# A change to a kernel

A Trainium2 kernel in raw Bass. Each change is traced through the code before it is run; then its result is given, and at the end why.

## The inputs

From the reference program:

~~~python
kernel_name = 'mk_prb_d1_jaxref_r4_0d889c'
_drawn_inputs = setup_inputs
def setup_inputs(seed: int=0):
    np.random.seed(seed)
    _w = jnp.asarray
    def _L0_attn_setup():
        import jax, jax.numpy as jnp
        import numpy as np
        B, S, E, H = (2, 512, 512, 16)
        NOPE, ROPE, VD = (128, 64, 128)
        QH = NOPE + ROPE
        LORA = 128
        ROPE_THETA = 10000.0
        EPS = 1e-06
        def _rope(xp, cos, sin):
            d2 = xp.shape[-1] // 2
            x1, x2 = (xp[..., :d2], xp[..., d2:])
            return jnp.concatenate([x1 * cos - x2 * sin, x2 * cos + x1 * sin], axis=-1)
        key = jax.random.key(seed)
        ks = jax.random.split(key, 5)
        sd = lambda n: 1.0 / np.sqrt(n)
        return {'x': jax.random.normal(ks[0], (B, S, E), jnp.float32), 'wq': jax.random.normal(ks[1], (E, H * QH), jnp.float32) * sd(E), 'wkv_a': jax.random.normal(ks[2], (E, LORA + ROPE), jnp.float32) * sd(E), 'wkv_b': jax.random.normal(ks[3], (LORA, H * (NOPE + VD)), jnp.float32) * sd(LORA), 'wo': jax.random.normal(ks[4], (H * VD, E), jnp.float32) * sd(H * VD), 'kv_norm_scale': jnp.ones((LORA,), jnp.float32)}
    _L0_attn_in = _L0_attn_setup()
    def _L0_ffn_setup():
        import math
        import jax, jax.numpy as jnp
        import numpy as np
        DIM = 512
        RANK = 8
        B, T = (4, 1024)
        def _orthogonal(key, n):
            a = jax.random.normal(key, (n, n), dtype=jnp.float32)
            q, r = jnp.linalg.qr(a)
            q = q * jnp.sign(jnp.diagonal(r))[None, :]
            return q
        key = jax.random.key(seed)
        kx, kf = jax.random.split(key)
        x = jax.random.normal(kx, (B, T, DIM), dtype=jnp.float32)
        fkeys = jax.random.split(kf, RANK)
        factors = jnp.stack([_orthogonal(fkeys[r], DIM) * (r + 1) ** (-0.5) for r in range(RANK)])
        bias = jnp.zeros((DIM,), dtype=jnp.float32)
        return {'x': x, 'factors': factors, 'bias': bias}
    _L0_ffn_in = _L0_ffn_setup()
    _d = {'L0_attn_x': _L0_attn_in['x'], 'L0_attn_wq': _L0_attn_in['wq'], 'L0_attn_wkv_a': _L0_attn_in['wkv_a'], 'L0_attn_wkv_b': _L0_attn_in['wkv_b'], 'L0_attn_wo': _L0_attn_in['wo'], 'L0_attn_kv_norm_scale': _L0_attn_in['kv_norm_scale'], 'L0_ffn_factors': _L0_ffn_in['factors'], 'L0_ffn_bias': _L0_ffn_in['bias']}
    _x0 = _d['L0_attn_x']
    _d['L0_attn_x'] = jax.random.normal(jax.random.fold_in(jax.random.key(seed), 1), (1, 2048, 512), dtype=_x0.dtype)
    del _x0
    return _d
def setup_inputs(seed=0):
    import zlib
    import numpy as np
    out = dict(_drawn_inputs(seed))
    spreads = {'L0_attn_kv_norm_scale': (1.0, 0.2), 'L0_ffn_bias': (0.0, 0.1)}
    factors = {}
    for name, (base, spread) in spreads.items():
        noise = np.random.default_rng([zlib.crc32(name.encode()), seed]).standard_normal(out[name].shape)
        drawn = base * np.exp(spread * noise) if base else spread * noise
        out[name] = jnp.asarray(drawn.astype(out[name].dtype))
    for name, factor in factors.items():
        out[name] = (out[name] * factor).astype(out[name].dtype)
    return out
~~~

## The kernel

This version passes the check below. Parts that the changes do not touch are left out, as marked.

~~~python
import itertools
from contextlib import ExitStack
import numpy as np
import concourse.bass as bass
from concourse import mybir
F32, F32R = mybir.dt.float32, mybir.dt.float32r
F16, BF16 = mybir.dt.float16, mybir.dt.bfloat16
ALU = mybir.AluOpType
ACT = mybir.ActivationFunctionType
AX_X = mybir.AxisListType.X
P = 128
S, E, H = 2048, 512, 16
NOPE, ROPE, VD, LORA, RANK = 128, 64, 128, 128, 8
QH, HALF = NOPE + ROPE, ROPE // 2
CH = 512
NT, NC, KE, QT = S // P, S // CH, E // P, CH // P
# ... lines 17 to 26 left out
ORDER = (3, 2, 1, 0)
NU = NC * H
PAIRS = tuple(QT * c // 2 + n for c in (ORDER[0],) + tuple(range(NC - 1)) for n in range(QT // 2))
FFN = tuple(QT * c + t for c in ORDER for t in range(QT))
FFN_UNITS = (H - 4,) + tuple(k * H + 5 for k in range(1, NC))
ADDS = NF - KE
SQUARED = 1 + ADDS // QT
HC = CH // 2
# ... lines 35 to 41 left out
def done(engine, step, g):
    order = STEPS[engine]
    if 2 * g > (NC - 1) * H or 2 * g == (NC - 1) * H and engine == "v_m":
# ... lines 45 to 48 left out
def block_slots(g):
# ... lines 50 to 52 left out
    if i >= (NC - 1) * H:
        at.update({"m3": (i, 0), "c12": (i, 0)})
    if i > (NC - 1) * H:
# ... lines 56 to 61 left out
def parts_at(i):
    if i == NU - 1:
        return i - 2, 2
    return i - 1, 2 if i == H else 1 if i <= (NC - 1) * H or i % 2 == 0 else 0
# ... lines 66 to 81 left out
def chunk(i):
    return ORDER[i // H]
# ... lines 84 to 87 left out
def pieces(c, r):
    w = [CH] * c + [(r + 1) * P]
    if c and r == 0:
        w[c - 1:] = [CH - P, 2 * P]
# ... lines 92 to 95 left out
def piece(i, r, p):
    return FIRST[i] + r * (chunk(i) + 1) + p
# ... lines 98 to 110 left out
def rows_done(R):
    i, r = divmod(R, QT)
    return piece(i, r, chunk(i)) + 1
# ... lines 114 to 122 left out
def fills(i, r):
# ... lines 124 to 132 left out
    if r == 0:
        if 1 <= i < H - 1:
            out.append(("q", i + 1))
        if H <= i <= (NC - 1) * H - 2 and i % 2 == 0:
# ... lines 137 to 145 left out
    if i == NU - 1 and r == 3:
        out.append(("pv", (i - 2, range(QT * (chunk(i - 2) + 1)))))
        out += [("out", (i - 3) * QT + t) for t in range(QT // 2, QT)]
        out += [("last", row) for row in LAST_ROWS]
# ... lines 150 to 163 left out
    if r == 1:
# ... lines 165 to 170 left out
        if H <= i <= (NC - 1) * H or i == NU - 2:
            out.append(("den", i - 1))
        if i + 1 <= (NC - 1) * H and parts_at(i + 1) == (i, r):
# ... lines 174 to 178 left out
    for e in range(2, NU, 2):
        if e <= H and (i, r) == pe_at(e):
            out += [("pe", e), ("rot", e), ("turn", e)]
        if H < e <= (NC - 1) * H and (i, r) == (e - 2, 0):
            out.append(("rot", e))
        if H < e <= (NC - 1) * H and (i, r) == (e - 2, 2):
            out.append(("turn", e))
        if e > (NC - 1) * H and (i, r) == (e - 2, 3):
            out += [("den", i - 1)] * (i > (NC - 1) * H) + [("pe", e), ("rot", e)]
        if e > (NC - 1) * H and (i, r) == (e - 1, 0):
# ... lines 189 to 191 left out
    if r == 3 and i % 2 and (NC - 1) * H < i < NU - 2:
        out.append(("den", i - 1))
    for e in ((i + 1, i + 2) if i >= (NC - 1) * H else ()):
        if (NC - 1) * H < e < NU and parts_at(e) == (i, r):
# ... lines 196 to 221 left out
    for k in range(1, NC):
# ... lines 223 to 234 left out
    for k in range(1, NC):
# ... lines 236 to 240 left out
LAST_HEADS = tuple(range(NU - 3, NU))
# ... lines 242 to 246 left out
def bank_order():
# ... lines 248 to 265 left out
    bank, before, last, held = {}, {}, {}, {}
    def take(key, b):
        bank[key], before[key], last[b] = b, last.get(b), key
# ... lines 269 to 289 left out
    return pre, bank, before
def build(nc, x, wq, wkv_a, wkv_b, wo, kvs, factors, bias, rope_t, rope_n, out):
    ctx = ExitStack()
    with ctx:
# ... lines 294 to 301 left out
        xT = sb("xT", [P, 2, KE, CH], F16)
        acc = sb("acc", [P, 2, QT, E], F32)
        st = sb("st", [P, NST, QT, 2, P], F16)
        ex = sb("ex", [P, NEX, CH], F32)
# ... lines 306 to 317 left out
        sqr = sb("sqr", [P, KE * CH], BF16)
# ... lines 319 to 333 left out
        tab = sb("tab", [P, 2, CH], F32)
        rot = sb("rot", [P, 2, CH], F32)
        junk = sb("junk", [P, CH], BF16)
        ktmp = sb("ktmp", [P, 4, 2, 2, HALF], F32)
        gm = sb("gm", [P, 4, NC], F32)
        rm = sb("rm", [P, 4], F32)
        nm = sb("nm", [P, 4], F32)
        ssum = sb("ssum", [P, 2, QT, NC], F32)
        tsum = sb("tsum", [P, 2, QT], F32)
        rden = sb("rden", [P, 2, QT], F32)
        ident = sb("ident", [P, P], F32)
        cmask = sb("cmask", [P, CH], BF16)
# ... lines 346 to 352 left out
        ps = ctx.enter_context(nc.psum_tensor("ps", [P, 8, CH], F32))
        q = sb("q", [P, 2, 3, CH], F16)
# ... lines 355 to 359 left out
        oT = sb("oT", [P, 2, 2, CH], F16)
# ... lines 361 to 363 left out
        with nc.sbuf_tensor("early", [P, 2, 4, 2, KE, CH], F16) as region:
            early = [region[:, 0, 0, :, :, :], region[:, 0, 1, :, :, :], region[:, 1, 3, :, :, :]]
        pT = sb("pT", [P, 2, 2 * NT, CH], F16)
# ... lines 367 to 383 left out
        last_wV = [pT[:, 0, 2 * NT - 8 + 2 * n:2 * NT - 6 + 2 * n, :] for n in range(len(LAST_HEADS))]
# ... lines 385 to 388 left out
        biasb = kept[:, CH:CH + E]
        latent_w = wa[:, :, :, :].rearrange("p a k n -> p (a k n)").bitcast(F32)
        turned_q = latent_w[:, 0:CH]
        wV_d = nc.dram_tensor("w_vo", [H, P, 2, E], F16).ap()
        wP_d = nc.dram_tensor("w_pe", [H // 2, P, 2, E], F16).ap()
        xT_d = nc.dram_tensor("x_t", [NC - 1, P, 2 * KE, CH], F16).ap()
        names = [
            "p_tq", "p_tkv", "p_wabs", "p_wvo", "p_xt", "p_kva", "p_kT", "p_ffn", "p_pe", "p_q", "p_out",
# ... lines 397 to 399 left out
            "a_q", "a_parts", "a_o", "a_exp", "a_pH",
# ... lines 401 to 405 left out
            "v_rm", "v_nm", "v_ffn", "v_den", "v_o", "v_out", "v_max",
            "g_zero", "g_const", "g_xn", "g_sk", "g_sv", "g_fac", "g_bias", "g_rot", "g_parts", "g_pL", "g_kk", "g_vH", "g_vL",
            "d_wq0", "d_wq1", "d_wo", "d_wp", "d_wk0", "d_wk1", "d_wk2", "d_wk3", "d_wv0", "d_wv1", "d_scl", "d_tab", "d_x0", "d_xb", "d_x1", "d_x2", "d_x3", "d_x4", "d_x5", "d_x6", "d_x7", "d_w", "d_wa", "d_bias",
            "d_ropen", "d_f0", "d_f1", "d_xTs", "d_acc", "d_xT", "d_out",
# ... lines 410 to 415 left out
        def bank(key):
            return ps[:, bank_of[key], :]
        def norm_sums(kind, n):
            if (kind, n) in bank_of:
                return bank((kind, n))[:, 0:4]
            return ps[:, OB, {"nrm": slice(0, 4), "nv": slice(4, 6), "nf": slice(8, 12)}[kind]]
        def by4(ap):
            return ap.rearrange("p (k n) -> p k n", k=KE)
        def latent_bank(p2):
            return ps[:, p2 % SBANKS, 0:2 * QH].rearrange("p (t n) -> p t n", t=2)
        def x_part(c, hl):
            return (xT if c == ORDER[0] else early[c])[:, hl, :, :]
        def plain(k, a):
            return tokens[k % 2][:, a, :, :]
        def token_block(k, a, kh, n):
            return plain(k, a)[:, 2 * kh:2 * kh + 2, n * HC:(n + 1) * HC]
        def weight_block(w, a):
            return wS[:, 2 * a + w if w < S2 else 2 * w + a, :]
        def summed(k, n, a):
            return token_sums[k % 2][n - 1][:, a, :, :]
        def weights_f(m, h, n):
            if m == 0:
                return (kept[:, n * HC:(n + 1) * HC] if h == 0 else (kept[:, 12 * P:14 * P], latent_w[:, CH:CH + HC])[n])
            return (kf, wf)[h][:, n * HC:(n + 1) * HC]
        def rotary(i):
            return rot[:, 0, :] if i < 2 else turned_q
        def two(ap):
            return ap.rearrange("p (k n) -> p k n", k=2)
        def token_count(k, n):
            return 10 * (k - 1) + (3, 5, 8, 10)[n - 1]
        def sum_part(m, n):
            return (S2, S4, S3, S1)[n], weights_f(m, 0 if n < 2 else 1, n % 2)
        snap = {"m1": kf[:, 0:HC], "m6": kf[:, HC:CH], "m5": wf[:, 0:HC]}
        def q_half(i, a, n):
            return q[:, i % 2, a, n * HC:(n + 1) * HC]
        def x_tile(t, hl):
            return x_part(t // QT, hl)[:, :, (t % QT) * P:(t % QT + 1) * P]
        def x_in(t):
            c = t // QT
            if c in ORDER[:2]:
                return acc[:, ORDER.index(c), t % QT, :]
            return acc_st[:, c, t % QT, :]
        def residual(t):
            return acc[:, ORDER.index(t // QT) % 2, t % QT, :]
        def s_bank(n):
            return ps[:, score_bank(n), :]
        def values_bank(i):
            return ps[:, OB, :] if i < NU - 1 else s_bank(piece(i, 0, 0))
        def stage(n, keys):
# ... lines 465 to 470 stand in the diff
            turned = pT[:, i % 2, 0:2 * keys // P, r * P:(r + 1) * P].rearrange("p (t a) n -> p a t n", a=2)
            b = s_bank(piece(i, QT - 1 - r, 0))
            return n, keys // P, b, b[:, 0:keys].rearrange("p (t n) -> p t n", n=P), turned
        def pair(i):
            return i % H // 2
        def kv_cols(m):
            return slice(0 if m < H else P, 2 * P if m >= 3 else P)
        block = ctx.enter_context(nc.Block())
        @block.tensor
        def _(e):
            def three(o, a, b, first=True, last=True, more=False):
                e.matmul(o, a[0], b[0], start=first, stop=False, skip_group_check=more)
                e.matmul(o, a[0], b[1], start=False, stop=False, skip_group_check=more)
                return e.matmul(o, a[1], b[0], start=False, stop=last, skip_group_check=more)
            def count(key):
                return key[1] // 2 + 1 if key[0] in ("pe", "nrm") else key[1] + 1
            def left(key):
                user = used_before[key]
                if user and user[0] == "s":
                    e.wait_ge(z["a_exp"], user[1] + 1)
                elif user and user[0] in LAST_READ:
                    e.wait_ge(z["v_m"], done("v_m", LAST_READ[user[0]], user[1]))
                elif user:
                    e.wait_ge(z["v_" + user[0]], count(user))
                    if user[0] == "wabs" and user[1] >= len(KEPT):
                        e.wait_ge(z["a_wf"], user[1] - len(KEPT) + 1)
            def free_bank(key):
                left(key)
                return bank(key)
            def outputs_bank_left():
                last = [k for k in pre_uses if bank_of[k] == OB][-1]
                e.wait_ge(z["v_" + last[0]], count(last))
            def wq_transpose(h):
                b = free_bank(("tq", h))
                e.wait_ge(z[f"d_wq{h % 2}"], 16 * (h // 2 + 1))
                for k4 in range(KE):
                    ins = e.transpose(b[:, k4 * P:(k4 + 1) * P], wsq[:, h % 2, k4, :], ident[:, :])
                ins.then_inc(z["p_tq"], 1)
            def kv_transpose(m):
                b = free_bank(("tkv", m))
                if m < H:
                    e.wait_ge(z["g_sk"], m // 2 + 1)
                    ins = e.transpose(b[:, 0:P], wsk[:, m % 4, :], ident[:, :])
                if m >= 3:
# ... lines 515 to 517 left out
            def norm(key, ready, columns):
                if key in bank_of:
                    free_bank(key)
                elif key == ("nv", 0):
                    e.wait_ge(z["a_exp"], 1 + max(n for n in range(FIRST[1]) if score_bank(n) == OB))
# ... lines 523 to 528 left out
            def w_abs(h):
# ... lines 530 to 532 left out
                for k4 in range(KE):
                    cols = slice(k4 * P, (k4 + 1) * P)
                    ins = three(b[:, cols], [wX[:, a, cols] for a in range(2)], [wKV[:, a, 0:P] for a in range(2)])
                ins.then_inc(z["p_wabs"], 1)
            def w_vo(h):
# ... lines 538 to 540 left out
                three(b, [wKV[:, a, P:2 * P] for a in range(2)], [wV[:, h % 2, a, :] for a in range(2)]).then_inc(
# ... lines 542 to 551 left out
            def latent_product(t):
# ... lines 553 to 558 left out
                for k4 in range(KE):
                    ins = three(latent_bank(t // 2)[:, t % 2, :], [x_tile(tile(t), a)[:, k4, :] for a in range(2)],
# ... lines 561 to 571 left out
            def ffn(n):
# ... lines 573 to 576 left out
                for k4 in range(KE):
                    x4 = [plain(n // QT, a)[:, k4, (t % QT) * P:(t % QT + 1) * P] for a in range(2)]
                    ins = three(b, x4, [ff[:, a, k4, :] for a in range(2)], k4 == 0, k4 == KE - 1)
                ins.then_inc(z["p_ffn"], 1)
            def q_latent(i):
                b = free_bank(("q", i))
                e.wait_ge(z["v_wabs"], i + 1)
                for k4 in range(KE):
                    ins = three(b, [wA[:, i % 2, a, k4 * P:(k4 + 1) * P] for a in range(2)],
                                [xT[:, a, k4, :] for a in range(2)], k4 == 0, k4 == KE - 1)
                ins.then_inc(z["p_q"], 1)
            def blocks(kind, o, w, b, first):
                for n in range(2):
                    ins = three(o[:, 0:HC], [weight_block(w, a)[:, n * P:(n + 1) * P] for a in range(2)],
                                [b[a][:, n, :] for a in range(2)], first and n == 0, n == 1, kind not in ("m1", "m2", "m7"))
                ins.then_inc(z["p_m"], 1)
            def q_blocks(kind, g):
# ... lines 594 to 603 left out
                elif kind == "m6":
# ... lines 605 to 608 left out
                    blocks("m6", bank(("m1", g)), S2, [summed(k, 2, a) for a in range(2)], False)
                elif kind == "m5":
                    e.wait_ge(z["a_m"], done("a_m", "m6", g))
                    blocks("m5", bank(("m1", g)), S1, [summed(k, 1, a) for a in range(2)], False)
                elif kind == "m3":
                    e.wait_ge(z["a_m"], done("a_m", "m5", g))
                    blocks("m3", bank(("m1", g)), S4, [token_block(k, a, 1, 1) for a in range(2)], False)
# ... lines 616 to 621 left out
                elif kind == "m4":
# ... lines 623 to 625 left out
                    blocks("m4", bank(("m7", g)), A22, [summed(k, 4, a) for a in range(2)], False)
            def q_rope(i):
# ... lines 628 to 634 left out
                for k4 in range(KE):
                    ins = three(b, [wP[:, a, k4 * P:(k4 + 1) * P] for a in range(2)],
                                [plain(i // H, a)[:, k4, :] for a in range(2)], k4 == 0, k4 == KE - 1)
                ins.then_inc(z["p_pe"], 1)
            def scores(i, r, p):
                n = piece(i, r, p)
                k0, keys = pieces(chunk(i), r)[p]
                b = s_bank(n)[:, 0:keys]
# ... lines 643 to 645 left out
                elif n > SBANKS:
                    e.wait_ge(z["a_exp"], bank_before(n) + 1)
# ... lines 648 to 652 left out
                if i == 0 and r == 0 and p < NC - 1:
# ... lines 654 to 661 left out
                e.matmul(b, q[:, i % 2, 1, qs], kTh[:, ks], start=False, stop=False)
                if r == 0 and p == 0:
                    e.wait_ge(z["g_parts"], 2 * i + 2)
                e.matmul(b, q[:, i % 2, 2, qs], kRh[:, ks], start=False, stop=False)
                e.matmul(b, q[:, i % 2, 2, qs], kRl[:, ks], start=False, stop=True).then_inc(z["p_s"], 1)
            def values(i, part):
                c = chunk(i)
                tiles = QT * (c + 1)
                if part.start == 0 and 0 < i < NU - 1:
                    e.wait_ge(z["v_o"], i)
                elif part.start == 0 and i == 0:
                    e.wait_ge(z["g_vL"], NP)
                if part.start == 0 and i < H:
                    e.wait_ge(z["v_nv"], i + 1)
                    e.wait_ge(z["v_nrm"], min(i + 3, H) // 2 + (i + 3 < H))
                    if i == SQUARED:
                        e.wait_ge(z["v_nf"], 1)
                for j in part:
                    n0 = max(0, j - QT * c) * P
                    for r in range(n0 // P, QT):
                        for p, (k0, keys) in enumerate(pieces(c, r)):
                            if k0 <= j * P < k0 + keys and (j * P == k0 or j == part.start):
                                if (i, r) in LAST_ROWS:
                                    e.wait_ge(z["v_last"], LAST_ROWS.index((i, r)) + 1)
                                else:
                                    e.wait_ge(*landed(piece(i, r, p)))
                    ins = three(values_bank(i)[:, n0:], [vH[:, j, :], vL[:, j, :]],
                                [pT[:, i % 2, 2 * j + a, n0:] for a in range(2)], j == 0, j == tiles - 1)
                if part.stop == tiles:
                    ins.then_inc(z["p_pv"], 1)
            def last_turned(i, r):
                n, tiles, b, _, _ = last_row(i, r)
                e.wait_ge(z["a_exp"], n + 1)
                for t in range(tiles):
                    ins = e.transpose(b[:, t * P:(t + 1) * P], ex[:, n % NEX, t * P:(t + 1) * P], ident[:, :])
                ins.then_inc(z["p_last"], 1)
            def head_output(n):
                i, t = divmod(n, QT)
                b = free_bank(("out", n))
                e.wait_ge(z["v_o"], i + 1)
                if i < H:
                    e.wait_ge(z["v_wvo"], i + 1)
                else:
                    if i in LAST_HEADS:
# ... lines 706 to 711 stand in the diff
            def fill(kind, n):
                if kind == "q":
                    q_latent(n)
                elif kind in ("m1", "m2", "m6", "m5", "m3", "m7", "m4"):
                    q_blocks(kind, n)
                elif kind == "pe":
                    q_rope(n)
                elif kind == "pv":
                    values(*n)
                elif kind == "last":
                    last_turned(*n)
                elif kind == "out":
                    head_output(n)
                elif kind == "wvo":
                    w_vo(n)
                elif kind == "tq":
                    wq_transpose(n)
                elif kind == "tkv":
                    kv_transpose(n)
                elif kind == "wabs":
                    w_abs(n)
                elif kind == "ffn":
                    ffn(n)
                elif kind == "nrm":
                    norm((kind, n), ("a_sqp", "a_sq0", "a_sq1", "a_r8"), nrm[:, :])
                elif kind == "nv":
                    norm((kind, n), ("a_sqv", "a_sqo"), nv[:, :])
                elif kind == "nf":
                    e.wait_ge(z["a_sqf"], KE)
                    norm((kind, n), (), nrf[:, :])
            e.wait_ge(z["g_const"], 1)
            for t in range(NT + 8):
                if t < NT:
                    transpose_x(t)
                if t == 1:
                    norm(("na", 0), ("a_sqa",), nra[:, :])
                if 0 <= t - 2 < NT:
                    latent_product(t - 2)
                if t % 2 == 0 and 0 <= t - 8 < NT:
                    keys(t // 2 - 4)
                if t == 7:
                    norm(("nrm", 0), ("a_sqp", "a_sq0", "a_sq1", "a_r8"), nrm[:, :])
                if t == 11:
                    wq_transpose(0)
# ... lines 756 to 773 left out
        def _(e):
# ... lines 775 to 808 left out
            def keys(p2):
                b = bank(("kT", p2))
# ... lines 811 to 814 left out
            def transpose_x(t):
                e.wait_ge(z["p_xt"], t + 1)
                e.activation(x_tile(tile(t), 0), by4(bank(("xt", t))), ACT.Copy).then_inc(z["a_xt"], 1)
# ... lines 818 to 852 left out
            def w_o(h):
                e.wait_ge(z["d_wo"], 16 * (h + 1))
                if h >= 2:
                    e.wait_ge(z["p_out"], (h - 1) * QT)
# ... lines 857 to 870 left out
            def q_latent(i):
                e.wait_ge(z["p_q"], i + 1)
                e.activation(q[:, i % 2, 0, :], bank(("q", i)), ACT.Copy, scale=BACK).then_inc(z["a_q"], 1)
            def weights_kept(h):
# ... lines 875 to 878 left out
                e.activation((kf, wf)[h % 2][:, 0:E], bank(("wabs", h)), ACT.Copy, scale=1.0 / WS).then_inc(z["a_wf"], 1)
# ... lines 880 to 892 left out
            def snapshot(kind, g):
# ... lines 894 to 899 left out
                e.activation(snap[kind], bank(("m1", g))[:, 0:HC], ACT.Copy, scale=BACK).then_inc(z["a_m"], 1)
            def block_high(kind, g):
                i = 2 * g
                if kind == "c12":
                    e.wait_ge(z["p_m"], done("p_m", "m3", g))
                    e.activation(q_half(i, 0, 1), bank(("m1", g))[:, 0:HC], ACT.Copy, scale=BACK).then_inc(z["a_m"], 1)
# ... lines 906 to 916 left out
            def exps(i, r, p):
                n = piece(i, r, p)
# ... lines 919 to 925 left out
                e.activation(ex[:, n % NEX, 0:keys], s_bank(n)[:, 0:keys], ACT.Exp,
                             bias=nm[:, (i * QT + r) % 4:(i * QT + r) % 4 + 1], scale=scales[:, pair(i), 2:3],
                             accum_out=ssum[:, i % 2, r, p:p + 1]).then_inc(z["a_exp"], 1)
# ... lines 929 to 933 left out
            def high_parts(i, r, p):
                n = piece(i, r, p)
# ... lines 936 to 940 left out
                e.wait_ge(z["a_exp"], n + 1)
                e.activation(stage(n, keys)[:, :, 0, :], ex[:, n % NEX, 0:keys].rearrange("p (t n) -> p t n", n=P),
                             ACT.Copy).then_inc(z["a_pH"], 1)
            def read_output(i):
                e.wait_ge(z["p_pv"], i + 1)
                if i >= 2:
                    e.wait_ge(z["p_out"], (i - 1) * QT)
                e.activation(oT[:, i % 2, 0, :], values_bank(i), ACT.Copy, scale=shrink(chunk(i))).then_inc(z["a_o"], 1)
# ... lines 949 to 1038 left out
            for i in range(NU + 2):
                for r in range(QT):
                    last = chunk(i) if i < NU else -1
                    soon = (last == 0 or i == (NC - 1) * H - 1) and r == 3 and i % 2
# ... lines 1043 to 1070 left out
        def _(e):
# ... lines 1072 to 1092 left out
            def root(y, n):
                return e.tensor_scalar(y.bitcast(I32), n.bitcast(I32), -0.5, ROOT, ALU.mult, ALU.add)
            def fourth_root(y, n):
                return e.tensor_scalar(y.bitcast(I32), n.bitcast(I32), 0.25, FOURTH, ALU.mult, ALU.add)
            def scale_pair(i):
# ... lines 1098 to 1100 left out
                e.tensor_reduce(t[:, 0:1], b[:, 0:3], AX_X, ALU.add)
# ... lines 1102 to 1105 left out
                e.tensor_scalar(t[:, 1:2], t[:, 2:3], lat[:, 4:5], None, ALU.add).then_inc(z["v_own"], 1)
# ... lines 1107 to 1141 left out
            def scale_latent():
                e.wait_ge(z["p_na"], 1)
                e.tensor_tensor(lat[:, 0:1], bank(("na", 0))[:, 0:1], tiny[:, :], ALU.max).then_inc(z["v_na"], 1)
# ... lines 1145 to 1154 left out
            def scale_factors():
                e.wait_ge(z["p_nf"], 1)
                e.tensor_reduce(fsc[:, 4:5], norm_sums("nf", 0), AX_X, ALU.add).then_inc(z["v_nf"], 1)
# ... lines 1158 to 1170 left out
            def wq_transpose(h):
                b = bank(("tq", h))
# ... lines 1173 to 1181 left out
            def kv_transpose(m):
                b = bank(("tkv", m))
# ... lines 1184 to 1203 left out
            def w_abs(h):
                b = bank(("wabs", h))
# ... lines 1206 to 1218 left out
            def w_vo(h):
                b = bank(("wvo", h))
# ... lines 1221 to 1229 left out
            def transpose_x(t):
                e.wait_ge(z["a_xt"], t + 1)
                e.tensor_tensor(x_tile(tile(t), 1), by4(bank(("xt", t))), x_tile(tile(t), 0), ALU.subtract).then_inc(
# ... lines 1233 to 1250 left out
            def keys(p2):
                b = bank(("kT", p2))
# ... lines 1253 to 1257 left out
            def ffn(n):
                a = residual(FFN[n])
                e.wait_ge(z["p_ffn"], n + 1)
                e.wait_ge(z["v_out"], (FFN_UNITS[n // QT] - 2) * QT + n % QT + 1)
                e.scalar_tensor_tensor(out=a, in0=bank(("ffn", n)), scalar=fsc[:, 2:3], in1=a, op0=ALU.mult,
                                       op1=ALU.add).then_inc(z["v_ffn"], 1)
            def q_latent(i):
                e.wait_ge(z["a_q"], i + 1)
                e.scalar_tensor_tensor(out=q[:, i % 2, 1, :], in0=bank(("q", i)), scalar=BACK, in1=q[:, i % 2, 0, :],
                                       op0=ALU.mult, op1=ALU.subtract).then_inc(z["v_q"], 1)
            def weight_sums(m):
# ... lines 1269 to 1274 left out
                e.tensor_tensor(f1b, f1, f1b, ALU.add).then_inc(z["v_sum"], 1)
                e.wait_ge(z["v_sum"], 2 * before + 1)
                e.tensor_tensor(f1, f0, f1, ALU.subtract).then_inc(z["v_sum"], 1)
            def blocks_sum(kind, g):
# ... lines 1279 to 1281 left out
                e.scalar_tensor_tensor(out=snap[at], in0=bank((use, g))[:, 0:HC], scalar=BACK, in1=snap[at],
                                       op0=ALU.mult, op1=ALU.add).then_inc(z["v_m"], 1)
            def block_low(g):
                e.wait_ge(z["a_m"], done("a_m", "c12", g))
                e.scalar_tensor_tensor(out=q_half(2 * g, 1, 1), in0=bank(("m1", g))[:, 0:HC], scalar=BACK,
                                       in1=q_half(2 * g, 0, 1), op0=ALU.mult, op1=ALU.subtract).then_inc(z["v_m"], 1)
            def q_rope(i):
                b = bank(("pe", i))
# ... lines 1290 to 1299 left out
            def maxima(i, r, p):
                n = piece(i, r, p)
                c = chunk(i)
                k0, keys = pieces(c, r)[p]
                b = s_bank(n)[:, 0:keys]
# ... lines 1305 to 1309 left out
                else:
                    e.tensor_tensor_reduce(out=b, in0=b, in1=cmask[:, CH - keys:CH], scale=1.0, scalar=NEG,
                                           op0=ALU.add, op1=ALU.max, accum_out=m).then_inc(z["v_max"], 1)
            def row_max(i, r):
                c = chunk(i)
                R = i * QT + r
                m = gm[:, R % 4, 0:1]
                e.wait_ge(z["v_max"], piece(i, r, c) + 1)
                if c:
                    m = rm[:, R % 4:R % 4 + 1]
                    e.tensor_reduce(m, gm[:, R % 4, 0:c + 1], AX_X, ALU.max).then_inc(z["v_rm"], 1)
                    e.wait_ge(z["v_rm"], min(R + 1, QT * H * (NC - 1)))
                if R >= 4:
                    e.wait_ge(z["a_exp"], rows_done(R - 4))
                if i < H and r == 0:
                    e.wait_ge(z["v_own"], made["scale", i // 2])
                e.tensor_scalar(nm[:, R % 4:R % 4 + 1], m, scales[:, pair(i), 3:4], head[:, 0:1], ALU.mult,
                                ALU.add).then_inc(z["v_nm"], 1)
            def last_low(i, r):
                _, _, _, b, turned = last_row(i, r)
                e.wait_ge(z["a_last"], LAST_ROWS.index((i, r)) + 1)
                e.tensor_tensor(turned[:, 1], b, turned[:, 0], ALU.subtract).then_inc(z["v_last"], 1)
            def denominators(i):
                c = chunk(i)
                s = ssum[:, i % 2, :, 0:c + 1]
                e.wait_ge(z["a_exp"], FIRST[i + 1])
                e.tensor_reduce(tsum[:, i % 2, :], s, AX_X, ALU.add).then_inc(z["v_own"], 1)
                e.wait_ge(z["v_own"], own())
                e.reciprocal(rtmp[:, i % 2, :], tsum[:, i % 2, :]).then_inc(z["v_own"], 1)
                e.wait_ge(z["v_own"], own())
                if i < H:
                    e.wait_ge(z["v_own"], made["vsc", i])
                e.scalar_tensor_tensor(out=rden[:, i % 2, :], in0=rtmp[:, i % 2, :], scalar=1.0 / (WS * shrink(c)),
                                       in1=vsc[:, i % H, 2:3].broadcast_to([P, QT]), op0=ALU.mult,
                                       op1=ALU.mult).then_inc(z["v_den"], 1)
            def read_output(i):
                e.wait_ge(z["a_o"], i + 1)
                e.scalar_tensor_tensor(out=oT[:, i % 2, 1, :], in0=values_bank(i), scalar=shrink(chunk(i)), in1=oT[:, i % 2, 0, :],
                                       op0=ALU.mult, op1=ALU.subtract).then_inc(z["v_o"], 1)
            def head_output(n):
                i, t = divmod(n, QT)
                k = i // H
                a = acc[:, k % 2, t, :]
                if i % H == 0:
                    e.wait_ge(z["g_bias"], k * QT + t + 1)
                if i == FFN_UNITS[k] - 1:
                    e.wait_ge(z["v_ffn"], k * QT + t + 1)
# ... lines 1357 to 1362 stand in the diff
            def fill(kind, n):
                if kind == "q":
                    q_latent(n)
                elif kind == "sum":
                    weight_sums(n)
                elif kind in ("m2", "s22", "m4"):
                    blocks_sum(kind, n)
                elif kind == "c12":
                    block_low(n)
                elif kind == "rot":
                    q_rope(n)
                elif kind == "out":
                    head_output(n)
                elif kind == "last":
                    last_low(*n)
                elif kind == "den":
                    denominators(n)
                elif kind == "wvo":
                    w_vo(n)
                elif kind == "tq":
                    wq_transpose(n)
                elif kind == "tkv":
                    kv_transpose(n)
                elif kind == "wabs":
                    w_abs(n)
                elif kind == "wpe_low":
                    w_pe(n)
                elif kind == "ffn":
                    ffn(n)
                elif kind == "nrm":
                    scale_pair(n)
                elif kind == "nv":
                    scale_value(n)
                elif kind == "nf":
                    scale_factors()
                elif kind == "ffl":
                    factors_low(n)
                elif kind == "wo_low":
                    w_o(n)
            norm_stats(0)
            for t in range(-4, NT + 8):
                if t % 2 == 0 and 0 <= t - 4 < NT:
                    latent((t - 4) // 2)
                if t == 7:
# ... lines 1407 to 1438 left out
            for i in range(NU + 2):
                for r in range(QT):
                    soon = (NC - 1) * H <= i < NU - 1
# ... lines 1442 to 1457 left out
        def _(e):
            def factor(i):
# ... lines 1460 to 1465 left out
                e.tensor_tensor(fsum[:, k4, :], fsum[:, k4, :], fland[:, n % 2, :], ALU.add).then_inc(z["g_fac"], 1)
# ... lines 1467 to 1473 left out
            def turned_keys(p2):
                turned = kt[p2 % 4][:, :, P:2 * P].rearrange("p t (a d n) -> p t a d n", a=2, d=2)
                e.wait_ge(z["v_kva"], p2 + 1)
                for d in (1, 0):
                    ins = e.tensor_tensor(turned[:, :, :, d, :], turned[:, :, :, 0, :], ktmp[:, p2 % 4, :, :, :],
                                          ALU.add)
                ins.then_inc(z["g_kk"], 1)
            def add_bias(n):
# ... lines 1482 to 1489 left out
                e.tensor_tensor(a, a, biasb if n < QT else wso[:, :], ALU.add).then_inc(z["g_bias"], 1)
# ... lines 1491 to 1501 left out
            def weights_kept(h):
# ... lines 1503 to 1507 left out
                for n in range(2):
                    at = slice(n * HC, (n + 1) * HC)
                    ins = e.tensor_tensor(weights_f(h // 2, h % 2, n), wA[:, h % 2, 0, at], wA[:, h % 2, 1, at], ALU.add)
# ... lines 1511 to 1530 left out
            def token_step(k, s):
                add, sub = ALU.add, ALU.subtract
# ... lines 1533 to 1554 left out
                elif s == 1:
                    own(k, 2)
                    e.tensor_tensor(tmp[0], tmp[0], tmp[1], add).then_inc(z["g_tsum"], 1)
                elif s == 2:
# ... lines 1559 to 1561 left out
                    e.tensor_tensor(tmp[1], tmp[1], lo[2, 2], add).then_inc(z["g_tsum"], 1)
# ... lines 1563 to 1568 left out
                elif s == 5:
                    own(k, 7)
                    e.tensor_tensor(tmp[2], tmp[2], tmp[0], add).then_inc(z["g_tsum"], 1)
                    token_low(k, 2)
                elif s == 6:
# ... lines 1574 to 1576 left out
                    e.tensor_tensor(tmp[0], tmp[0], lo[2, 1], add).then_inc(z["g_tsum"], 1)
# ... lines 1578 to 1586 left out
            def q_rope(i):
# ... lines 1588 to 1591 left out
                e.tensor_tensor(rotary(i), rot[:, 0, :], rot[:, 1, :], ALU.add).then_inc(z["g_rot"], 1)
            def rope_parts(i):
# ... lines 1594 to 1597 left out
                else:
                    u, r = parts_at(i)
                    e.wait_ge(z["g_pL"], piece(u, r, chunk(u)) + 1)
# ... lines 1601 to 1609 left out
            def normalize(t):
# ... lines 1611 to 1613 left out
                e.tensor_scalar(xn[:, t % NEX, :], x_in(tile(t)), rstd[:, 1, t:t + 1], rstd[:, 2, t:t + 1], ALU.mult,
                                ALU.add).then_inc(z["g_xn"], 1)
            def low_parts(i, r, p):
                n = piece(i, r, p)
# ... lines 1618 to 1634 left out
            e.affine_select(out=cmask[:, :], in_=cmask[:, :], compare_op=ALU.is_ge, fill=NEG, base=CH - P,
                            pattern=[[-1, CH]], channel_multiplier=1).then_inc(z["g_const"], 1)
# ... lines 1637 to 1686 left out
        def _(e):
            wqv = wq.rearrange("(k p) n -> p k n", p=P)
            def load_x(p2):
# ... lines 1690 to 1692 left out
                dst = (acc[:, ORDER.index(c), t:t + 2, :] if c in ORDER[:2] else acc_st[:, c, t:t + 2, :])
# ... lines 1694 to 1738 left out
            def load_table(c):
                e.dma_start(tab[:, :, :], rope_t[:, :, c * CH:(c + 1) * CH]).then_inc(z["d_tab"], 16)
# ... lines 1741 to 1759 left out
                                    "lB": (slice(2 * S3, 2 * A22 + 2), "d_sA1", "m4")}[kind]
                if n == 0:
                    e.wait_ge(z[stored], 16 * (H // 2))
                    if kind == "lA":
                        e.wait_ge(z["g_sum"], 6 * sums_before(0) + 6)
                    if kind == "lB":
                        e.wait_ge(z["d_sS"], 16 * (H // 2))
                else:
                    e.wait_ge(z["p_m"], done("p_m", left, g - 1))
                e.dma_start(wS[:, at, :], wS_d[g % G0, :, at, :]).then_inc(z["d_" + kind], 16)
            def load_vo(i):
                if i < H + 2:
                    e.wait_ge(z[f"d_sV{i % 2}"], 16 * (H // 2))
                e.wait_ge(z["p_out"], (i - 1) * QT)
                e.dma_start(wV[:, i % 2, :, :], wV_d[i % H]).then_inc(z[f"d_lV{i % 2}"], 16)
            def load_last_vo():
                e.wait_ge(z["p_pv"], H)
                for i in LAST_HEADS:
                    e.dma_start(last_wV[i - LAST_HEADS[0]], wV_d[i % H]).then_inc(z["d_lVo"], 16)
            def load_pe(i):
                if i == H:
                    e.wait_ge(z["d_sP"], 16 * (H // 2))
                e.wait_ge(z["p_pe"], i // 2)
                e.dma_start(wP[:, :, :], wP_d[i % H // 2]).then_inc(z["d_lP"], 16)
            def load_chunk(k):
                if k == 1:
                    e.wait_ge(z["d_xTs"], 16 * (NC - 1))
                    e.wait_ge(z["v_ff"], KE)
                else:
                    e.wait_ge(z["p_pe"], (k - 1) * H // 2)
                    e.wait_ge(z["p_ffn"], (k - 1) * QT)
                    if k == 2:
                        e.wait_ge(z["p_q"], H)
                    else:
                        e.wait_ge(z["p_m"], done("p_m", "m4", (k - 1) * G0 - 1))
                for a in range(2):
                    e.dma_start(plain(k, a), xT_d[ORDER[k], :, a * KE:(a + 1) * KE, :]).then_inc(z["d_xT"], 16)
            def load_residual(k):
                e.wait_ge(z["d_out"], 16 * QT * (k - 1))
                rows = x[ORDER[k] * CH:(ORDER[k] + 1) * CH, :]
                e.dma_start(acc[:, k % 2, :, :], rows.rearrange("(t p) n -> p t n", p=P)).then_inc(z["d_acc"], 16)
            def load_bias(dst):
                e.dma_start(dst, bias.rearrange("(a n) -> a n", a=1).broadcast_to([P, E])).then_inc(
                    z["d_bias"], 16)
# ... lines 1804 to 1809 stand in the diff
                e.dma_start(out[row:row + P, :], acc[:, k % 2, t, :]).then_inc(z["d_out"], 16)
            def transpose(i, r, p):
                n = piece(i, r, p)
                k0, keys = pieces(chunk(i), r)[p]
                if r == 0 and p == 0:
                    if i < 2:
                        e.wait_ge(z["d_xTs"], 16 * (NC - 1))
                    if i >= 2:
                        e.wait_ge(z["p_pv"], i - 1)
                if (i, r) in LAST_ROWS:
                    return
                e.wait_ge(z["g_pL"], n + 1)
                e.dma_start_transpose(
                    pT[:, i % 2, 2 * (k0 // P):2 * (k0 + keys) // P, r * P:(r + 1) * P],
                    stage(n, keys).rearrange("p t a n -> p (t a n)")).then_inc(landed(n)[0], 16)
            load_x(0)
            load_x(1)
            e.dma_start(wa_f, wkv_a.rearrange("(k p) n -> p k n", p=P)).then_inc(z["d_wa"], 16)
            e.dma_start(scl[:, 0:1], kvs.rearrange("(p a) -> p a", a=1)).then_inc(z["d_scl"], 16)
            load_x(2)
            load_x(3)
            for m in range(2):
                load_wk(m)
                load_wq(m)
            e.dma_start(ropen[:, :, :, :], rope_n).then_inc(z["d_ropen"], 16)
            load_x(4)
            load_x(5)
            load_wp(0)
            load_x(6)
            load_x(7)
            load_wk(2)
            load_wk(3)
            load_wv(3)
            load_table(ORDER[0])
            load_bias(biasb)
            load_wo(0)
            load_wk(4)
            store_chunk(0)
            load_wq(2)
            load_wp(2)
            store_chunk(1)
            store_chunk(2)
            store_abs(0)
            store_pe(0)
# ... lines 1854 to 1856 left out
            for i in range(NU + 2):
                k, h = divmod(i, H)
                for r in range(QT):
# ... lines 1860 to 1866 left out
                    if i < NU:
                        for p in range(chunk(i) + 1):
                            transpose(i, r, p)
                    if r == 0:
                        if 4 <= i + 3 <= H + 2:
                            load_wv(i + 3)
                        if 1 <= i and i + 1 < H:
                            store_abs(i + 1)
                    if (i, r) == (0, 2):
                        store_abs(1)
                    if r == (3 if i == NU - 1 else 0):
                        if H <= i - 1 < LAST_HEADS[0]:
                            load_vo(i - 1)
                    if (i, r) == (2 * H + 8, 1):
                        load_last_vo()
                    for m in SUMMED:
                        if (i, r) == sum_slots(m)[3]:
                            store_sums(m)
                    for kind, at, first, later in (("lA", (-3, 1), (-2, 1), (-3, 1)), ("lS", (-2, 0), (-2, 2), (-2, 1)),
                                                   ("lB", (-2, 3), (-1, 0), (-2, 1))):
                        for g in range(G0, NU // 2):
                            on = first if g == G0 else later if 2 * g >= (NC - 1) * H else at
                            if (i, r) == (2 * g + on[0], on[1]):
                                load_blocks(kind, g)
                    if r == 3 and 1 <= i <= H:
                        store_vo(i - 1)
                    if r == 3 and i % 2 == 0 and i + 2 < H:
                        store_pe(i + 2)
                        if i + 4 < H:
                            load_wp(i + 4)
                    if i == 0 and r >= 2:
                        load_factor(KE + r - 2)
                    if 1 <= i and KE + (i - 1) * QT + r + 2 < NF:
                        load_factor(KE + (i - 1) * QT + r + 2)
                    if r == (2 if i < H else 0) and i % 2 and H <= i + 3 < NU:
                        load_pe(i + 3)
                    if r == 1 and h == H - 3 and k + 1 < NC:
                        e.wait_ge(z["v_pe"], (k + 1) * H // 2)
                        load_table(ORDER[k + 1])
                    if r == 0 and k + 1 < NC and h == (4 if k else H - 4):
                        load_chunk(k + 1)
                    if r == 3 and h == 4 and 2 <= k + 1 < NC:
                        load_residual(k + 1)
                    if r == 2 and i == H:
# ... lines 1911 to 1918 stand in the diff
            e.wait_ge(z["d_sV0"], 16 * (H // 2))
            e.wait_ge(z["d_sS"], 16 * (H // 2))
def rope_tables():
    inv = (1.0 / np.float32(10000.0) ** (np.arange(0, ROPE, 2, dtype=np.float32) / np.float32(ROPE)))
    ang = (np.arange(S, dtype=np.float32)[:, None] * inv.astype(np.float32)).astype(np.float32)
    cos, sin = np.cos(ang), np.sin(ang)
    by_row = np.empty((P, 2, S), np.float32)
    cos, sin = cos * np.float32(BACK), sin * np.float32(BACK)
    by_row[:, 0] = np.tile(cos.T, (4, 1))
    by_row[:, 1] = np.concatenate([-sin.T, -sin.T, sin.T, sin.T])
    by_pos = np.stack([cos, -sin, sin], 1).reshape(NT, P, 3, HALF).transpose(1, 0, 2, 3)
    return by_row, np.ascontiguousarray(by_pos)
def kernel(L0_attn_x, L0_attn_wq, L0_attn_wkv_a, L0_attn_wkv_b, L0_attn_wo, L0_attn_kv_norm_scale,
           L0_ffn_factors, L0_ffn_bias):
    import concourse.bacc as bacc
    from concourse.bass_utils import run_bass_kernel_spmd
    rope_t, rope_n = rope_tables()
    arrays = {"x": np.ascontiguousarray(L0_attn_x).reshape(S, E), "wq": L0_attn_wq, "wkv_a": L0_attn_wkv_a,
              "wkv_b": L0_attn_wkv_b, "wo": L0_attn_wo, "kvs": L0_attn_kv_norm_scale,
              "factors": L0_ffn_factors, "bias": L0_ffn_bias, "rope_t": rope_t, "rope_n": rope_n}
    arrays = {n: np.ascontiguousarray(a) for n, a in arrays.items()}
    nc = bacc.Bacc("TRN2", target_bir_lowering=False, num_devices=1,
                   dynamic_dma_scratch_size=1024)
    ins = [nc.dram_tensor(n + "_in", a.shape, F32, kind="ExternalInput").ap() for n, a in arrays.items()]
    out = nc.dram_tensor("layer_out", (S, E), F32, kind="ExternalOutput").ap()
    build(nc, *ins, out)
    r = run_bass_kernel_spmd(nc, [{n + "_in": a for n, a in arrays.items()}], core_ids=[0])
    return r.results[0]["layer_out"].reshape(1, S, E)
~~~

## The check

Each version is built for the chip and then run in the instruction-level simulator with its race detector on. The run must end, and the outputs must be finite and agree with the reference within bounds. A version can fail by a data race, a semaphore race, a deadlock, NaN or inf, wrong values, a read of memory that it has not written, or a refusal by the build. The simulator fills memory that was never written with NaN and refuses most reads of bytes that still belong to an earlier tile. The race detector takes semaphore waits and drains, with what follows from them, as order. Queue order serves between TensorE's matmuls and transposes, except in the row-tile case below; on another engine it does not order a compute instruction's write after an earlier compute instruction's read, whatever the distance. It also counts as data races, when nothing orders them, two engines on one PSUM bank and 32-partition quadrant, reads included; two matmuls from different row tiles of one tiling mode into one bank and quadrant; and two Pool instructions in which different Q7 cores both read or both write the same 16 partitions, the cores being counted from each operand's start partition. A wait on an engine's compute instruction covers its earlier compute instructions. Most reads of SBUF or PSUM bytes last written under another tensor's name are refused, padding included.

## Change 1, to the kernel above

~~~diff
--- before.py
+++ after.py
@@ -465,6 +465,7 @@
             return st[:, n % NST, 0:keys // P, :, :]
         def landed(n):
             return z[f"d_pT{n % NST}"], 16 * (n // NST + 1)
+        half_bank = s_bank(piece(NU - 1, QT - 2, 0))[:, 0:HC]
         def last_row(i, r):
             n = piece(i, r, 0)
             keys = pieces(chunk(i), r)[0][1]
@@ -706,6 +707,13 @@
                         e.wait_ge(z["d_lVo"], 16 * len(LAST_HEADS))
                     else:
                         e.wait_ge(z[f"d_lV{i % 2}"], 16 * ((i - H) // 2 + 1))
+                if n == NU * QT - 1:
+                    w = last_wV[i - LAST_HEADS[0]]
+                    o = [oT[:, i % 2, a, t * P:(t + 1) * P] for a in range(2)]
+                    e.wait_ge(z["a_exp"], piece(NU - 1, QT - 2, 0) + 1)
+                    three(half_bank, o, [w[:, a, 0:HC] for a in range(2)]).then_inc(z["p_out"], 1)
+                    three(b[:, HC:CH], o, [w[:, a, HC:CH] for a in range(2)]).then_inc(z["p_out"], 1)
+                    return
                 three(b, [oT[:, i % 2, a, t * P:(t + 1) * P] for a in range(2)],
                       [(last_wV[i - LAST_HEADS[0]] if i in LAST_HEADS else wV[:, i % 2, :, :])[:, a, :]
                        for a in range(2)]).then_inc(z["p_out"], 1)
@@ -1357,6 +1365,14 @@
                 if n >= QT:
                     e.wait_ge(z["v_out"], n - QT + 1)
                 e.wait_ge(z["v_den"], i + 1)
+                if n == NU * QT - 1:
+                    e.wait_ge(z["p_out"], n + 1)
+                    e.scalar_tensor_tensor(out=a[:, 0:HC], in0=half_bank, scalar=rden[:, i % 2, t:t + 1], in1=a[:, 0:HC],
+                                           op0=ALU.mult, op1=ALU.add).then_inc(z["v_out"], 1)
+                    e.wait_ge(z["p_out"], n + 2)
+                    e.scalar_tensor_tensor(out=a[:, HC:CH], in0=bank(("out", n))[:, HC:CH], scalar=rden[:, i % 2, t:t + 1],
+                                           in1=a[:, HC:CH], op0=ALU.mult, op1=ALU.add).then_inc(z["v_out"], 1)
+                    return
                 e.wait_ge(z["p_out"], n + 1)
                 e.scalar_tensor_tensor(out=a, in0=bank(("out", n)), scalar=rden[:, i % 2, t:t + 1], in1=a,
                                        op0=ALU.mult, op1=ALU.add).then_inc(z["v_out"], 1)
@@ -1804,6 +1820,12 @@
             def store_chunk(c):
                 e.wait_ge(z["v_xt"], QT * (c + 2))
                 e.dma_start(xT_d[c], early[c].rearrange("p a k n -> p (a k) n")).then_inc(z["d_xTs"], 16)
+            def store_halves(k, t):
+                row = ORDER[k] * CH + t * P
+                e.wait_ge(z["v_out"], NU * QT)
+                e.dma_start(out[row:row + P, 0:HC], acc[:, k % 2, t, 0:HC]).then_inc(z["d_out"], 16)
+                e.wait_ge(z["v_out"], NU * QT + 1)
+                e.dma_start(out[row:row + P, HC:CH], acc[:, k % 2, t, HC:CH]).then_inc(z["d_out"], 16)
             def store_output(k, t):
                 e.wait_ge(z["v_out"], (k * H + H - 1) * QT + t + 1)
                 row = ORDER[k] * CH + t * P
@@ -1911,8 +1933,11 @@
                         e.wait_ge(z["v_wo"], H)
                         load_bias(wso[:, :])
                     if h == 1 and k >= 1:
-                        store_output(k - 1, r)
-            e.wait_ge(z["d_out"], 16 * NT)
+                        if k == NC and r == QT - 1:
+                            store_halves(k - 1, r)
+                        else:
+                            store_output(k - 1, r)
+            e.wait_ge(z["d_out"], 16 * (NT + 1))
             for n in range(NST):
                 e.wait_ge(z[f"d_pT{n}"], 16 * len(range(n, PIECES - len(LAST_ROWS), NST)))
             e.wait_ge(z["d_sA0"], 16 * (H // 2))
~~~

### Trace

1. The hunks in order.
 - Setup: adds `half_bank`, the first 256 columns of the score bank of head 63, row 2.
 - TensorE `head_output`: for n = 255, two three-matmul groups go into `half_bank` and `b[:, HC:CH]`, with two `p_out` increments.
 - VectorE `head_output`: for n = 255, two accumulations into halves of `acc[:, 1, 3, :]`, with two `v_out` increments.
 - DMA queue: adds `store_halves`, two half-row stores on `d_out`.
 - Unit loop: chooses `store_halves` at k == NC, r == 3, and the closing wait becomes `16 * (NT + 1)`.

2. Setup. NC = 4, H = 16, NU = 64 and QT = 4. `ORDER[3]` is 0, so head 63 works on chunk 0 with one piece per row, and `piece(63, r, 0)` = FIRST[63] + r. `half_bank` is bank `score_bank(FIRST[63] + 2)`, columns 0:256, which is 1 KiB and inside a 2 KiB bank. `s_bank` is defined above it. It adds no storage.

3. Operands of the TensorE groups. For n = 255, `divmod` gives i = 63, t = 3. `LAST_HEADS` is 61, 62, 63, so `w` is `last_wV[2]`, which is `pT[:, 0, 28:30, :]`, shape [128, 2, 512]. `w[:, a, 0:HC]` and `w[:, a, HC:CH]` are [128, 256] fp16. `o[a]` is `oT[:, 1, a, 384:512]`, [128, 128] fp16. Outputs are [128, 256] fp32 in PSUM, which TensorE may write. The first matmul of each group has `start=True` and the third has `stop=True`. Each group starts fresh, so no earlier bits matter.

4. Who wrote those bytes? `load_last_vo` fills `last_wV` under the `pT` name, and the `d_lVo` wait at 16 * 3 is kept above the new branch. The new branch also sits after `e.wait_ge(z["v_o"], i + 1)`, that is `v_o` >= 64, which covers both oT parts because VectorE's low part waits for `a_o` >= 64. Head 63's values read `pT[:, 1]`, and nothing printed rewrites slot 0 rows 28:30 at the end.

5. Can earlier users of the half bank still be active? The score of row 2 is read by VectorE `maxima` and then by ScalarE `exps`. The new wait `a_exp` >= piece + 1 covers the exponential, whose `nm` bias follows the maximum. If row 1 is in `LAST_ROWS`, `last_row(63, 1)` turns into `s_bank(piece(63, 2, 0))`, the same bank, read by ScalarE and then by VectorE `last_low`. For head 63, `values` at j = 0 loops r from 0 to 3. Each `pieces(0, r)` begins at key 0, so it waits for all four rows, with `v_last` for those in `LAST_ROWS`. `p_pv`, `a_o` and `v_o` follow, so these reads are also finished.

6. Is it the bank that head 63's values use? `values_bank(63)` is `s_bank(piece(63, 0, 0))`, row 0's bank, two pieces away. Its readers are closed by `v_o` >= 64 anyway.

7. Could an earlier output tile occupy the half bank? `left` contains `if user and user[0] == "s"`, so some keys do follow scores in score banks. If ("out", 252), 253 or 254 sat in this one, the new group would need a `v_out` wait. `free_bank(("out", 255))` looks only at its own bank's last user. The assignment is in the left-out lines of `bank_order`, so this stays undecided. The same lines decide whether `b` and `half_bank` are one bank. If they were, VectorE reading the left half could meet TensorE writing the right half, a PSUM collision by the Trainium skill's PSUM page. Nothing printed shows either. The explicit wait on row 2's exponential fits a bank whose last user is that score.

8. With distinct banks, the pair overlaps safely: VectorE reads `half_bank` after `p_out` >= 256 while TensorE may write `b`. The second read waits for `p_out` >= 257.

9. `p_out` values. Tiles 0 to 254 give 255, the first half 256, the second 257. VectorE waits n + 1 = 256 and n + 2 = 257. The other printed `p_out` waits use counts at or below (NU - 1) * QT, before the extra increment. All increments come from TensorE.

10. VectorE branch. k = 3 gives `a = acc[:, 1, 3, :]`. `e.wait_ge(z["v_out"], n - QT + 1)` is 252, covering tile 251, the previous update of the same 512 columns. Both halves are therefore ordered after it, and they are disjoint from each other. `v_den` >= 64 covers `rden[:, 1, 3:4]`. The feed-forward addition for k = 3 belongs to unit 53, and unit 52's outputs wait for `v_ffn`, so it is long past. Each instruction has one PSUM tensor input and one SBUF input, and writes fp32 to SBUF. Legal.

11. `v_out` values. Through tile 254 it is 255, then 256 and 257. `store_output(3, 0..2)` waits (3 * 16 + 15) * 4 + t + 1 = 253, 254, 255. `store_halves` waits 256 and then 257. The first store reads columns 0:256 while VectorE writes columns 256:512, so no byte is shared.

12. Loop placement. `range(NU + 2)` ends at i = 65, where k = 4, h = 1. r = 0, 1, 2 take `store_output`, and r = 3 takes `store_halves`. For k = 1, 2, 3 the old path remains. The row is `ORDER[3] * 512 + 384` = 384. The two stores fill out[384:512] in halves, so all 512 columns are written.

13. `d_out`. There are 15 whole stores and 2 halves, 17 increments of 16, making 272. The final wait is 16 * 17 = 272, so no store is left behind and none is waited for in vain. `load_residual` waits 16 * 4 * (k - 1), for k = 2 and 3, at 64 and 128, well before the extra store; its counts do not change.

14. Can the new `a_exp` wait block? That exponential needs nothing from tile 255, and `values` for head 63 already needed row 2. It is satisfied on arrival, so it adds no cycle.

15. The weights, arithmetic and scale `rden` match the whole-tile form column for column, so values should agree. Counts and operands all close. The riskiest new access is TensorE's write into `half_bank`. The `a_exp` wait, together with `v_o` >= 64, closes its score and turned-row users, while the placement of output tiles stays in unseen lines. The forecast is a pass, with a PSUM race as the remaining risk.

Verdict before the run: it passes the check (chance of passing: 74 in 100).

### Result

The version passed the check. It also gave the right result on a Trainium2 chip.

## Why change 1 passed

A near version failed with a data race:

~~~text
PsumBankConflict: PSUM bank conflict (core 0): DVE READ(ps) and the earlier PE WRITE(ps) both use PSUM bank 7, partitions 0-31, and nothing orders them: the earlier instruction is PE instruction #8324 and engine DVE is only synchronized with PE instructions through #8321.
Prior Instruction I-11598 :  PE Matmult out=[dt.float32@ps_set+3840:[[4096, 128], [1, 256]]] in=[dt.float16@pT_set+14592:[[32768, 128], [1, 256]], dt.float16@oT_set+1920:[[2048, 128], [1, 128]]] start_tensor_calc=False stop_tensor_calc=True tile_size=(128, 128) tile_position=(0, 0)  update:S[s_p_out]++1
[cut]
~~~

From that version to this one:

~~~diff
--- before.py
+++ after.py
@@ -712,5 +712,5 @@
                     o = [oT[:, i % 2, a, t * P:(t + 1) * P] for a in range(2)]
                     e.wait_ge(z["a_exp"], piece(NU - 1, QT - 2, 0) + 1)
-                    three(half_bank, o, [w[:, a, 0:HC] for a in range(2)]).then_inc(z["p_out"], n + 1)
+                    three(half_bank, o, [w[:, a, 0:HC] for a in range(2)]).then_inc(z["p_out"], 1)
                     three(b[:, HC:CH], o, [w[:, a, HC:CH] for a in range(2)]).then_inc(z["p_out"], 1)
                     return
~~~

The easiest place to break is the second half of tile 255. TensorE writes `b[:, HC:CH]` in the output bank, and VectorE reads `bank(("out", n))[:, HC:CH]` behind `e.wait_ge(z["p_out"], n + 2)`.

Tiles 0 to 254 leave `p_out` at 255. With `.then_inc(z["p_out"], 1)` the first group makes it 256 and the second 257, so the wait for 257 passes only after the second group.

The near version's first group used `.then_inc(z["p_out"], n + 1)`, adding 256. That made 511, and both VectorE waits passed at once. Its message fits: the matmul writes at `ps_set+3840`, which is 7 * 512 + 256, the right half of bank 7. It has `stop_tensor_calc=True`, so it ends the second group. VectorE is synchronized only through #8321, likely the end of the first group, three matmuls before #8324. The message does not identify the read's instruction; likely it is the second accumulation.

The first read overlaps the second group's writes with no order between them. Its pass therefore implies that `half_bank` is not bank 7, because the checker counts two engines on one PSUM bank and quadrant as a race. The PSUM page gives the same rule for the chip. The chip run gave the right result.

The trace in hindsight. The forecast was right. Steps 8 and 9 decided it: 255 whole tiles, then 256 and 257, matched to the waits n + 1 and n + 2. The near version breaks exactly that count. Recounted, 28:30 for the last weights, 252 for `v_out`, 253 to 257 for the stores and 272 for `d_out` all hold. One sentence of step 9 is false, without effect on the forecast: the printed whole-tile wait `e.wait_ge(z["p_out"], n + 1)` reaches 253, 254 and 255 for tiles 252 to 254, above (NU - 1) * QT = 252, though still before the extra increment. Step 7 rested on the left-out `bank_order` lines and said so. The pass settles its two doubts for the checker: `b` and `half_bank` are distinct banks, and no unordered output tile occupies the half bank.

To carry over. When one matmul group is split into two that are consumed separately, recount the semaphore after each increment against each reader's threshold, and check that the half being read and the half being written lie in different PSUM banks.
